# A change to a kernel

A Trainium2 kernel in raw Bass. Each change is traced through the code before it is run; then its result is given, and at the end why.

## The inputs

The reference program's inputs, by name, type and shape:

~~~text
L0_attn_x: float32 [2, 1024, 128]
L0_attn_Wq: float32 [128, 128]
L0_attn_Wk: float32 [128, 128]
L0_attn_Wv: float32 [128, 128]
L0_attn_Wo: float32 [128, 128]
L0_attn_Wd: float32 [1, 128]
L0_attn_bd: float32 [1]
L0_attn_out_scale: float32 [1]
L0_ffn_routers: float32 [4, 128, 16]
L0_ffn_W1: float32 [16, 128, 512]
L0_ffn_W2: float32 [16, 512, 128]
L1_attn_W_ctrl: float32 [128, 864]
L1_attn_b_ctrl: float32 [864]
L1_attn_W_block: float32 [64, 2, 2]
L1_attn_qconv_w: float32 [128, 4]
L1_attn_kconv_w: float32 [128, 4]
L1_attn_vconv_w: float32 [128, 4]
L1_attn_rms_m_w: float32 [8]
L1_attn_rms_v_w: float32 [128]
L1_attn_W_out: float32 [256, 128]
L1_attn_b_out: float32 [128]
L1_ffn_router_w: float32 [8, 128]
L1_ffn_router_b: float32 [8]
L1_ffn_expert_w: float32 [8, 128, 128]
L1_ffn_expert_b: float32 [8, 128]
~~~

## The kernel

This version passes the check below. Parts that the changes do not touch are left out, as marked.

~~~python
import math
import concourse.bass as bass
from concourse import mybir
from contextlib import ExitStack
F32 = mybir.dt.float32
BF16 = mybir.dt.bfloat16
I32 = mybir.dt.int32
ALU = mybir.AluOpType
ACT = mybir.ActivationFunctionType
AX_X = mybir.AxisListType.X
def build(nc, ins, out):
    x_in = ins["L0_attn_x"]
    B, S, D = x_in.shape
    P = 128
    N = B * S
    NT = N // P
    TB = S // P
# ... lines 18 to 23 left out
    G = 4
    NG = NT // G
# ... lines 26 to 31 left out
    HD = ins["L1_attn_rms_m_w"].shape[0]
# ... lines 33 to 37 left out
    HS = 2
    HP = H // HS
    DP = D // HS
    CH = P // HS
    C = N // CH
    NC = S // C
    CB = 512 // C
    SB = 512 // DP
    XN = 2 * HD * HP * HD
    QR = 4
# ... lines 48 to 69 stand in the diff
    EXPERTS_AT = {6: 1, 7: 2, 8: 3, 9: 4, 10: 5, 12: 6, 14: 7, 15: 8, 17: 9, 19: 10, **{2 * t - 2: t for t in range(11, NT)}}
    SUMS_AT = {5: 0, 7: 1, 8: 2, 9: 3, 11: 4, 13: 5, 15: 6, 16: 7, 18: 8, 20: 9, **{2 * t + 1: t for t in range(10, NT - 2)},
               2 * NT - 2: NT - 2, 2 * NT - 1: NT - 1}
# ... lines 73 to 84 stand in the diff
    with ExitStack() as ctx:
        def sb(name, shape, dt=F32):
            return ctx.enter_context(nc.sbuf_tensor(name, shape, dt))
        def sem(name):
            return ctx.enter_context(nc.semaphore(name))
        PS = ctx.enter_context(nc.psum_tensor("PS", [P, 8, 512], F32))
        W1s = sb("W1s", [P, E * FF])
        W2s = sb("W2s", [P, E * FC * D])
        xres = sb("xres", [P, NT, D])
        xrow = sb("xrow", [P, NT, XW])
        xcur = xrow[:, :, 0:D]
        xT = sb("xT", [P, N])
        slotbuf = sb("slotbuf", [P, 4 * S])
        blank = slotbuf[:, 0:NS * XW].rearrange("p (t d) -> p t d", d=XW)
        qT = sb("qT", [P, N])
        kT = sb("kT", [P, N])
        vtok = sb("vtok", [P, NT, D])
# ... lines 102 to 104 left out
        ident = sb("ident", [P, P])
# ... lines 106 to 110 left out
        after = sb("after", [P, P])
# ... lines 112 to 129 left out
        mx = sb("mx", [P, NT])
# ... lines 131 to 157 left out
        cosb = sb("cosb", [P, S])
# ... lines 159 to 163 left out
        obias = sb("obias", [P, D])
# ... lines 165 to 170 left out
        wo_m = sb("wo_m", [P, D])
        wo_v = sb("wo_v", [P, D])
        headsel = sb("headsel", [P, H])
        headmean = sb("headmean", [P, H])
# ... lines 175 to 181 stand in the diff
        abraw = sb("abraw", [P, C, 2 * HP])
        ab = sb("ab", [P, C, 2 * HP])
        nstd = wraw[:, :, :].rearrange("p n d -> p (n d)").rearrange("p (n m) -> p n m", n=2)
        scratch = plane_tmp[:, :]
        vprod = wT[:, :, :].rearrange("p n d -> p (n d)")[:, 0:8 * VC].rearrange("p (r i q c) -> p r i q c", r=2, i=2, q=2)
        yprod = scratch[:, 0:4 * VC].rearrange("p (r i c) -> p r i c", r=2, i=2)
        ysum = scratch[:, 4 * VC:6 * VC].rearrange("p (r c) -> p r c", r=2)
        mpair = scratch[:, 6 * VC:6 * VC + 4 * VP].rearrange("p (r i c) -> p r i c", r=2, i=2)
# ... lines 190 to 192 left out
        y0 = sb("y0", [P, 2, VC])
# ... lines 194 to 196 left out
        U = 2 * S
# ... lines 198 to 203 left out
        sinp = kp
# ... lines 205 to 207 left out
        Mt = mpl.rearrange("p r i (t c) -> p r i t c", t=VL)
        Zt = zneg.rearrange("p r (t c) -> p r t c", t=VL)
# ... lines 210 to 218 left out
        keys = PS[:, 7, 0:KB * DP].rearrange("p (t h i) -> p t h i", t=KB, h=HP)
        pred = PS[:, 7, KB * DP:KB * DP + 2 * HD * HP].rearrange("p (c h) -> p c h", h=HP)
        aX = u[2][:, 0:XN].rearrange("p (c h i) -> p c h i", h=HP, i=HD)
        qXw = [v.rearrange("p (i n) -> p i n", i=HD)
               for v in (u[3][:, 0:XN], u[3][:, XN:2 * XN], u[1][:, XN:2 * XN], u[2][:, XN:2 * XN])]
        qX = [v.rearrange("p i (c h) -> p c h i", h=HP) for v in qXw]
# ... lines 225 to 239 stand in the diff
        osq = wdec[:, :, :].rearrange("p b t -> p (b t)")
        ostd = ex[:, :, :].rearrange("p t e -> p (t e)")
        oinv = rt[:, :, :].rearrange("p t e -> p (t e)")
        oinvx = u[0]
        mT = u[1]
        selT = abraw[:, :, :].rearrange("p t h -> p (t h)")
        def part_rows(q):
            return slice(q * DP, (q + 1) * DP)
# ... lines 248 to 256 left out
        dve_seq = sem("dve_seq")
# ... lines 258 to 329 left out
        r_ready = sem("r_ready")
        rT_mm = sem("rT_mm")
        rT_ev = sem("rT_ev")
        trans_mm = sem("trans_mm")
        trans_ev = sem("trans_ev")
        qt0_ready = sem("qt0_ready")
        bd_ready = sem("bd_ready")
        s0_ready = sem("s0_ready")
# ... lines 338 to 344 stand in the diff
        ysum_mm = sem("ysum_mm")
        ysum_ev = sem("ysum_ev")
# ... lines 347 to 365 stand in the diff
        oinv_ready = sem("oinv_ready")
        oinvx_ready = sem("oinvx_ready")
        oinv_tr = sem("oinv_tr")
        m_ready = sem("m_ready")
# ... lines 370 to 385 left out
        def _(sp):
            for g in range(NG):
                sp.dma_start(xres[:, g * G:(g + 1) * G, :], x_tiles[:, g * G:(g + 1) * G, :]).then_inc(ld_x[g], 16)
# ... lines 389 to 415 left out
            def vector_part():
                for b in range(B):
                    half = slice(b * D // 2, (b + 1) * D // 2)
# ... lines 419 to 424 left out
            def matrix_part():
                for q in range(HS):
                    for j in range(HD):
                        rows = q * DP + j * HP
# ... lines 429 to 432 left out
            for l in range(L):
                def load_tile(i, c):
# ... lines 435 to 442 left out
                    if l + 1 < L:
                        to, rows = (xs_tiles[l + 1][:, k, :], blank[:, k, :]) if isinstance(k, int) else \
# ... lines 445 to 454 left out
                for g in range(NG):
                    tt = slice(g * G, (g + 1) * G)
                    sp.dma_start(xcur[:, tt, :], y_tiles[:, tt, :]).then_inc(ld_tok[g], 16)
# ... lines 458 to 466 left out
            for n, g in enumerate(ORDER):
                sp.wait_ge(x3_ready, n + 1)
                sp.dma_start(out_tiles[:, g * G:(g + 1) * G, :], xres[:, g * G:(g + 1) * G, :]).then_inc(st_out, 16)
            sp.wait_ge(st_out, 16 * NG)
        @block.gpsimd
        def _(pool):
            seq = [0]
            def step(ins_):
                seq[0] += 1
                ins_.then_inc(pool_seq, 1)
                pool.wait_ge(pool_seq, seq[0])
# ... lines 478 to 508 left out
            for i in range(HD):
                step(pool.affine_select(out=head3, in_=head3, compare_op=ALU.not_equal, fill=1.0,
                                        base=-HP * i, pattern=[[-DP, HS], [-1, HP]], channel_multiplier=1))
            step(pool.tensor_scalar(headmean[:, :], headof[:, :], 1.0 / HD, None, ALU.mult))
            step(pool.memset(headin[:, :], 0.0))
            for i in range(P // HP):
                step(pool.affine_select(out=headin[:, :], in_=headin[:, :], compare_op=ALU.not_equal, fill=1.0,
                                        base=-HP * i, pattern=[[-1, HP]], channel_multiplier=1))
            step(pool.memset(perm[:, :], 0.0))
            perm4 = perm[:, :].rearrange("p (j i h) -> p j i h", j=JP, h=HP)
# ... lines 519 to 527 stand in the diff
            pool.wait_ge(consts1, 1)
            for l in range(L):
# ... lines 530 to 577 left out
            def vec_fill(stride):
                if stride == 4:
                    n, m, z = VQ, mpair[:, :, :, 0::2], zpair[:, :, 0::2]
                else:
                    n, m, z = VP, Mt[:, :, :, VL - 1, 0::2], Zt[:, :, VL - 1, 0::2]
                step(pool.tensor_tensor(yprod[:, :, :, 0:n], m, y0[:, :, 0::stride].unsqueeze(1).to_broadcast([P, 2, 2, n]), ALU.mult))
                step(pool.tensor_tensor(ysum[:, :, 0:n], yprod[:, :, 0, 0:n], yprod[:, :, 1, 0:n], ALU.add))
                return pool.tensor_tensor(y0[:, :, stride // 2::stride], ysum[:, :, 0:n], z, ALU.add)
# ... lines 586 to 608 left out
            for t in range(C):
# ... lines 610 to 612 left out
                pool.tensor_tensor(qX[t % QR], X[(t + 1) % 2], Qc[:, t, :, :].unsqueeze(1).to_broadcast([P, 2 * HD, HP, HD]),
                                   ALU.mult).then_inc(r_ready, 1)
# ... lines 615 to 626 left out
                elif t == 4 + VSTEPS:
                    m, z = Mt[:, :, :, VL - 1, :], Zt[:, :, VL - 1, :]
                    step(vec_join(m[:, :, :, 1::2], z[:, :, 1::2], m[:, :, :, 0::2], z[:, :, 0::2], mpair, zpair, VP, ALU.add))
                elif t == 5 + VSTEPS:
                    step(vec_join(mpair[:, :, :, 1::2], zpair[:, :, 1::2], mpair[:, :, :, 0::2], zpair[:, :, 0::2], mquad, zquad, VQ,
                                  ALU.add))
                    step(pool.memset(y0[:, :, 0], 0.0))
# ... lines 634 to 664 stand in the diff
            def step(ins_):
                seq[0] += 1
                ins_.then_inc(dve_seq, 1)
                dve.wait_ge(dve_seq, seq[0])
            def mark(ins_):
                seq[0] += 1
                ins_.then_inc(dve_seq, 1)
                return seq[0]
            def norm_mean(n, g):
# ... lines 674 to 676 left out
                else:
                    dve.wait_ge(ld_tok[g], 16 * L)
                    dve.wait_ge(attn_added, B * (TB // G))
# ... lines 680 to 750 left out
            def attention(b):
                for j in reversed(range(TB)):
# ... lines 753 to 759 left out
                    bank = 2 * (n % 2)
# ... lines 761 to 836 left out
            def bank():
# ... lines 838 to 924 left out
            for t in range(C):
# ... lines 926 to 929 left out
                if t == 0:
                    pred_t = mark(dve.tensor_copy(pred[:, T_, :], Kc[:, 0, :, :].rearrange("p h i -> p i h")))
                    pred_r = mark(dve.tensor_scalar(pred[:, R_, :], v, -1.0, None, ALU.mult))
                    dve.wait_ge(dve_seq, pred_t)
                    outer_t = mark(dve.tensor_tensor(outer[0], pred[:, T_, :].unsqueeze(3).to_broadcast([P, HD, HP, HD]),
                                                     bkey, ALU.mult))
                    dve.wait_ge(dve_seq, loaded)
                else:
                    dve.wait_ge(x_new, 2 * t)
                    prod_r = mark(dve.tensor_tensor(prodR, x[:, R_, :, :], key, ALU.mult))
                    dve.wait_ge(dve_seq, prod_t)
                    pred_t = mark(dve.tensor_reduce(pred[:, T_, :], prodT, AX_X, ALU.add))
                    dve.wait_ge(dve_seq, prod_r)
                    sum_r = mark(dve.tensor_reduce(pred[:, R_, :], prodR, AX_X, ALU.add))
                    dve.wait_ge(dve_seq, pred_t)
                    outer_t = mark(dve.tensor_tensor(outer[0], pred[:, T_, :].unsqueeze(3).to_broadcast([P, HD, HP, HD]),
                                                     bkey, ALU.mult))
                    dve.wait_ge(dve_seq, sum_r)
# ... lines 948 to 954 left out
                dve.wait_ge(dve_seq, outer_t)
                dve.wait_ge(ax_ready, t + 1)
                if t >= 2:
                    dve.wait_ge(r_ready, t - 1)
                dve.tensor_tensor(xn[:, T_, :, :], aX[:, T_, :, :], outer[0], ALU.subtract).then_inc(x_new, 1)
                dve.wait_ge(dve_seq, pred_r)
                outer_r = mark(dve.tensor_tensor(outer[1], pred[:, R_, :].unsqueeze(3).to_broadcast([P, HD, HP, HD]),
                                                 bkey, ALU.mult))
                if t < C - 1:
                    if (t + 1) % KB == 0:
                        loaded = next_keys(t + 1)
                        dve.wait_ge(dve_seq, loaded)
                    dve.wait_ge(x_new, 2 * t + 1)
                    prod_t = mark(dve.tensor_tensor(prodT, xn[:, T_, :, :],
# ... lines 969 to 991 stand in the diff
            dve.wait_ge(trans_ev, 4)
            for b in range(B):
                dve.tensor_tensor(BD[:, 0, b, :, :].rearrange("p c (i h) -> p c i h", h=HP),
# ... lines 995 to 1004 stand in the diff
                src = PS[:, half, :].rearrange("p (c t) -> p c t", t=C)
                cc = slice(half * (CH // NG), (half + 1) * (CH // NG))
                dve.tensor_tensor(oT[:, half * 512:(half + 1) * 512].rearrange("p (c t) -> p c t", t=C), src,
                                  olocT[:, :, cc].rearrange("p t c -> p c t"), ALU.add).then_inc(o_ready, 1)
            def lengths(n):
                half = ORDER[n]
                dve.wait_ge(ostd_ready, n + 1)
                dve.reciprocal(oinv[:, half * G * H:(half + 1) * G * H],
                               ostd[:, half * G * H:(half + 1) * G * H]).then_inc(oinv_ready, 1)
            def normed(n):
                half = ORDER[n]
                dve.wait_ge(o_ready, n + 1)
                dve.wait_ge(oinv_tr, n + 1)
                cols = slice(half * 512, (half + 1) * 512)
                dve.scalar_tensor_tensor(out=mT[:, cols], in0=oT[:, cols], scalar=wmcol[:, 0:1], in1=PS[:, half, :],
                                         op0=ALU.mult, op1=ALU.mult).then_inc(m_ready, 1)
            def result(n):
                half = ORDER[n]
# ... lines 1023 to 1068 stand in the diff
        @block.scalar
        def _(act):
            def norm_squares(n, g):
                act.wait_ge(centred, n * NG + g + 1)
                act.activation(xT[:, g * 512:(g + 1) * 512].rearrange("p (t d) -> p t d", t=G),
                               xcur[:, g * G:(g + 1) * G, :], ACT.Square).then_inc(squared, 1)
            def norm_roots(n, g):
                tt = slice(g * G, (g + 1) * G)
                act.wait_ge(ln_var, n * NG + g + 1)
                act.activation(stat[:, 2, tt], stat[:, 1, tt], ACT.Sqrt).then_inc(ln_std, 1)
            def tokens_T(l, g):
                act.wait_ge(xt_tr, l * NG + g + 1)
                act.activation(xT[:, g * 512:(g + 1) * 512], PS[:, g % 2, :], ACT.Copy).then_inc(xt_ready, 1)
# ... lines 1082 to 1086 left out
            def qkv():
                for n in range(3 * NG):
                    act.wait_ge(qkv_mm, n + 1)
                    bank = PS[:, 5 + n % 3, :]
# ... lines 1091 to 1095 left out
                    act.activation(dst, bank, ACT.Copy).then_inc(qkv_ready, 1)
            def attention(b):
                for j in reversed(range(TB)):
# ... lines 1099 to 1102 left out
                    act.activation(wdec[:, n % 2, 0:w], dist[:, S - w:S], ACT.Exp,
                                   scale=ldec[:, 2, b * TB + j:b * TB + j + 1]).then_inc(decay_w, 1)
                act.wait_ge(ret_mm, (b + 1) * TB)
                for h in range(S // 512):
                    if b:
                        act.wait_ge(proj_mm, b * (TB // G))
                    act.activation(retT[:, h * 512:(h + 1) * 512], PS[:, 4 + h, :], ACT.Copy).then_inc(ret_ev, 1)
            def tile_act(l, i, c):
# ... lines 1111 to 1117 left out
                if c >= 2:
# ... lines 1119 to 1123 left out
                    act.activation(yring[:, r, :], PS[:, 4 + c % 2, 0:D], ACT.Copy,
                                   scale=slot_w[:, r:r + 1]).then_inc(y_ev, 1)
# ... lines 1126 to 1147 left out
            def bank():
# ... lines 1149 to 1151 left out
            def plane(n, dst, func):
                by_chunk = dst.rearrange("p (t c) -> p c t", t=VL)
                for h in range(S // 512):
                    act.activation(by_chunk[:, h * 512 // VL:(h + 1) * 512 // VL, :], bank().rearrange("p (c t) -> p c t", t=VL),
                                   func, bias=pbias[:, n:n + 1]).then_inc(pa_ev, 1)
# ... lines 1157 to 1159 left out
            def first_tap(n):
                act.wait_ge(pads, 1)
                act.activation(post[n].rearrange("p (b t) -> p b t", b=B), pre[:, n, :, 0:S], ACT.Copy,
                               scale=taps[:, n, 0:1]).then_inc(tap_ready, 1)
# ... lines 1164 to 1194 left out
            act.activation(cosp, angp, ACT.Sin, scale=0.5).then_inc(sincos, 1)
            act.activation(sinp, angp, ACT.Sin).then_inc(sincos, 1)
# ... lines 1197 to 1206 left out
            for g in range(NG):
                act.activation(Vc[:, g * SB:(g + 1) * SB, :, :].rearrange("p t h i -> p (t h i)"), bank(), ACT.Copy).then_inc(pa_ev, 1)
# ... lines 1209 to 1218 left out
            def reads_evac(g):
# ... lines 1220 to 1223 left out
                bank = PS[:, g % READ_BANKS, :].rearrange("p (t q c) -> p q t c", t=G, q=HS)
# ... lines 1225 to 1228 left out
            def expert_scale(n):
# ... lines 1230 to 1232 left out
                act.wait_ge(y1_mm, t + 1)
                act.wait_ge(sel_ready, 1)
                for e in range(n % 2 * (E1 // 2), (n % 2 + 1) * (E1 // 2)):
                    o = act.activation(scaled[:, t % 2, e, :], PS[:, 4 + e // 4, e % 4 * D:(e % 4 + 1) * D], ACT.Copy,
                                       scale=sel[:, t, e:e + 1])
                if n % 2:
                    o.then_inc(y1_ev, 1)
            for t in range(C):
# ... lines 1241 to 1245 left out
                if 2 <= t < 2 + NG:
                    g = t - 2
                    act.wait_ge(gate_mm, g + 1)
                    act.activation(gate[:, g * G:(g + 1) * G, :].rearrange("p t d -> p (t d)"), PS[:, 6, :],
                                   ACT.Sigmoid).then_inc(gate_ev, 1)
# ... lines 1251 to 1255 left out
                if t == SELT_AT:
                    act.wait_ge(selT_mm, 1)
                    act.activation(selT, PS[:, 1, :], ACT.Copy).then_inc(selT_ev, 1)
            for n in range(2):
                act.wait_ge(trans_mm, 2 + n)
# ... lines 1261 to 1279 stand in the diff
                act.activation(osq[:, half * 512:(half + 1) * 512], oT[:, half * 512:(half + 1) * 512],
                               ACT.Square).then_inc(osq_ready, 1)
            def roots(n):
                half = ORDER[n]
                act.wait_ge(oms_mm, n + 1)
                act.activation(ostd[:, half * G * H:(half + 1) * G * H], PS[:, half, 0:G * H], ACT.Sqrt,
                               bias=eps_col[:, 0:1]).then_inc(ostd_ready, 1)
            def spread(n):
                half = ORDER[n]
                act.wait_ge(oinv_ready, n + 1)
                act.activation(oinvx[:, half * 512:(half + 1) * 512].rearrange("p (n j h) -> p n j h", j=HD, h=HP),
                               oinv[:, half * G * H:(half + 1) * G * H].rearrange("p (n h) -> p n h", h=HP)
                               .unsqueeze(2).to_broadcast([P, G * HS, HD, HP]), ACT.Copy).then_inc(oinvx_ready, 1)
            def blocks(g):
                if g >= 2:
                    for b in range(B):
                        act.wait_ge(scan_mm[b], CG * (g - 1) - 1)
                for h in range(HP):
# ... lines 1298 to 1331 stand in the diff
                roots(n)
                spread(n)
        @block.tensor
        def _(pe):
# ... lines 1336 to 1355 left out
            def ranks(l, g):
                pe.wait_ge(hot_ready, l * NG + g + 1)
                tiles = range(g * G, (g + 1) * G)
# ... lines 1359 to 1369 left out
            def qkv():
                pe.wait_ge(w_ready, 1)
                for n in range(3 * NG):
                    if n >= 3:
                        pe.wait_ge(qkv_ready, n - 2)
                    bank = PS[:, 5 + n % 3, :]
# ... lines 1376 to 1547 left out
            def experts(t):
# ... lines 1549 to 1553 left out
                m.then_inc(y1_mm, 1)
            def expert_sum(t):
                pe.wait_ge(y1_ev, t + 1)
                g, n = t // G, t % G
                if t == 0:
                    pe.wait_ge(selT_ev, 1)
                    pe.wait_ge(ld_ebias, 16 * G)
                    pe.wait_ge(gate_ev, NG)
                if n == 0 and g:
                    pe.wait_ge(ysum_ev, g)
# ... lines 1564 to 1567 left out
            def transitions():
                pe.wait_ge(x_new, 2 * C)
# ... lines 1570 to 1573 left out
                o.then_inc(trans_mm, 1)
                pe.wait_ge(rT_ev, C // G - 1)
                for n in range(2):
                    for i in range(4):
                        o = pe.transpose(PS[part_rows(0), 2 + n, i * P:(i + 1) * P],
                                         x.rearrange("p c h i -> p (c h) i")[:, 0:DP, n * 4 + i], ident[:, :])
                    o.then_inc(trans_mm, 1)
# ... lines 1581 to 1589 stand in the diff
                if t % G == 0 and g >= READ_BANKS:
                    pe.wait_ge(rT_ev, g - READ_BANKS + 1)
                elif t % G == 0 and g == 1:
                    pe.wait_ge(selT_ev, 1)
                pe.wait_ge(r_ready, t + 1)
# ... lines 1595 to 1601 left out
            for t in range(C):
# ... lines 1603 to 1609 left out
                if t < NG:
                    if t:
                        pe.wait_ge(gate_ev, t)
# ... lines 1613 to 1622 left out
                    expert_sum(SUMS_AT[t])
                if t:
# ... lines 1625 to 1662 stand in the diff
                for t in range(G):
                    tt = half * G + t
                    m = pe.matmul(PS[:, half, t * H:(t + 1) * H], osq[:, tt * P:(tt + 1) * P], headmean[:, :],
                                  start=True, stop=True)
                m.then_inc(oms_mm, 1)
            def turn(n):
                half = ORDER[n]
                pe.wait_ge(oinvx_ready, n + 1)
                for t in range(G):
# ... lines 1672 to 1720 stand in the diff
        "L0_attn_out_scale", "L0_ffn_routers", "L0_ffn_W1", "L0_ffn_W2", "L1_attn_W_ctrl", "L1_attn_b_ctrl",
        "L1_attn_W_block", "L1_attn_qconv_w", "L1_attn_kconv_w", "L1_attn_vconv_w", "L1_attn_rms_m_w",
# ... lines 1723 to 1744 left out
~~~

## The check

Each version is built for the chip and then run in the instruction-level simulator with its race detector on. The run must end, and the outputs must be finite and agree with the reference within bounds. A version can fail by a data race, a semaphore race, a deadlock, NaN or inf, wrong values, a read of memory that it has not written, or a refusal by the build. The simulator fills memory that was never written with NaN and refuses most reads of bytes that still belong to an earlier tile.

## Change 1, to the kernel above

~~~diff
--- before.py
+++ after.py
@@ -48,22 +48,19 @@
     JP = P // DP
     CG = 4
     LOGIT_BANKS = (2, 5, 6, 7)
-    CS, SR = 2, 4
     KB = 4
     READ_BANKS = 2
-    NCS = NC // CS
     VL = 16
     VC = S // VL
     VP = VC // 2
     ORDER = (0, 2, 1, 3)
-    LAG = 3
     VQ = VP // 2
-    VFINAL = 2
-    VADD = VFINAL + 2 * (3 + B) + 1
-    VSUM, VINV = VADD + 1, VADD + 4
-    VPROJ = VINV + 1
-    READS_AT = NC // 2 + LAG + 1
-    LEN_AT, TURN_AT = READS_AT + 2, READS_AT + 5
+    VT = 4
+    VPIECES = VL // VT
+    QB = 4
+    READS_AT = NC // 2 + 1
+    SQUARES_AT, LEN_AT, TURN_AT, NORM_AT = READS_AT + 2, READS_AT + 4, READS_AT + 6, READS_AT + 8
+    VMS_AT = NC - 6
     ROUTE_AT = 1
     HALVES_AT = {4: (0, 1), 6: (2, 3), 7: (4, 5), 8: (6, 7), 15: (14, 15), 20: (20, 21),
                  **{t: (t - 1,) for t in range(9, 15)}, **{t: (t,) for t in range(16, 20)}, **{t: (t + 1,) for t in range(21, C - 1)}}
@@ -73,12 +70,12 @@
     SELT_AT = 4
     BK_AT = 2
     VSTEPS = C - 12
-    VPER = 3
+    VPER = 4
     U_EV = 5 * NG + 3 * 2
     V_EV = U_EV + NG
     C_EV = V_EV + 2 * 2
     assert B * NC * HS == P and B * (D // 2) == P and OFF[-1] == NCTRL
-    assert VPROJ + 2 * NG < NC and TURN_AT + 2 < NC
+    assert NORM_AT + 2 < VMS_AT + 3 < NC
     assert D == P and (NS - PRE) % UT == 0 and PRE > R and B + 1 < L
     xs_dram = [nc.dram_tensor(f"sorted_x{l}", [NS * P, XW], F32, kind="Internal") for l in range(L)]
     y_dram = nc.dram_tensor("results", [N + NS * P, D], F32, kind="Internal")
@@ -175,7 +172,7 @@
         headof = sb("headof", [P, H])
         headin = sb("headin", [P, HP])
         perm = sb("perm", [P, P])
-        seqmean = sb("seqmean", [P, B])
+        vmean = sb("vmean", [P, 1])
         eps_col = sb("eps_col", [P, 1])
         eps_kq = sb("eps_kq", [P, 1])
         ones_row = sb("ones_row", [1, P])
@@ -225,15 +222,14 @@
         qeffT = u[4].rearrange("p (t c) -> p t c", t=C)
         olocT = swt[:, :, :].rearrange("p b (t c) -> p (b t) c", c=CH)
         PT = qT[:, 0:HD * CH].rearrange("p (i c) -> p i c", i=HD)
-        QT = qT[:, HD * CH:2 * HD * CH].rearrange("p (j c) -> p j c", j=HD)
         QT0 = u[2][:, 0:HD * CH].rearrange("p (q m c) -> p q m c", q=HS, c=CH)
-        Sall = kT[:, 0:HD * CH].rearrange("p (c j) -> p c j", j=HD)
+        Sbd = [v.rearrange("p (c m) -> p c m", m=DP) for v in (vtok[:, :, :].rearrange("p t d -> p (t d)"), xT[:, :])]
+        Qps = PS[:, 7, :].rearrange("p (j c) -> p c j", c=CH)
         BD = u[3][:, U // 2:U // 2 + 2 * B * CG * DP].rearrange("p (n b c m) -> p n b c m", n=2, b=B, c=CG)
-        BDS = u[3][:, 0:SR * B * CS * DP].rearrange("p (n b c m) -> p n b c m", n=SR, b=B, c=CS)
         gate = u[5].rearrange("p (t d) -> p t d", d=D)
-        vproj = u[6].rearrange("p (t d) -> p t d", d=D)
+        gbias = u[6].rearrange("p (t d) -> p t d", d=D)
         vT = u[7].rearrange("p (b t) -> p b t", b=B)
-        vsq = slotbuf[:, 0:U].rearrange("p (r t) -> p r t", r=2)
+        vsq = slotbuf[:, 0:U].rearrange("p (b t) -> p b t", b=B)
         vstd, vinv = mx[:, :].rearrange("p (b t) -> p b t", b=B), first
         scaled = u[6].rearrange("p (n e o) -> p n e o", n=2, e=E1)
         oT = u[2]
@@ -338,7 +334,6 @@
         z_ready = sem("z_ready")
         scan_mm = [sem(f"scan_mm{b}") for b in range(B)]
         s_ready = [sem(f"s_ready{b}") for b in range(B)]
-        bds_ready = sem("bds_ready")
         corr_mm = sem("corr_mm")
         y1_mm = sem("y1_mm")
         y1_ev = sem("y1_ev")
@@ -347,19 +342,19 @@
         o_ready = sem("o_ready")
         planes_ready = sem("planes_ready")
         vec_done = sem("vec_done")
-        v_ready = sem("v_ready")
+        v_dve = sem("v_dve")
+        v_pool = sem("v_pool")
+        vbc_mm = sem("vbc_mm")
+        vn_ready = sem("vn_ready")
+        bd_pool = sem("bd_pool")
         vsq_ready = sem("vsq_ready")
         vms_mm = sem("vms_mm")
         vstd_ready = sem("vstd_ready")
         vinv_ready = sem("vinv_ready")
-        vp_mm = sem("vp_mm")
-        vp_ev = sem("vp_ev")
         gate_mm = sem("gate_mm")
         gate_ev = sem("gate_ev")
-        vadd_ready = sem("vadd_ready")
         xg_ready = sem("xg_ready")
         bd_first = sem("bd_first")
-        bds_last = sem("bds_last")
         osq_ready = sem("osq_ready")
         oms_mm = sem("oms_mm")
         ostd_ready = sem("ostd_ready")
@@ -519,9 +514,7 @@
             step(pool.affine_select(out=perm4, in_=perm4, compare_op=ALU.not_equal, fill=1.0,
                                     base=0, pattern=[[-DP, JP], [-1, HD], [-HD, HP]], channel_multiplier=1))
             step(pool.memset(sel[:, :, :], 0.0))
-            step(pool.memset(seqmean[:, :], 0.0))
-            for b in range(B):
-                step(pool.memset(seqmean[b * P // B:(b + 1) * P // B, b:b + 1], 1.0 / D))
+            step(pool.memset(vmean[:, :], 1.0 / D))
             step(pool.memset(eps_col[:, :], 1e-6))
             step(pool.memset(eps_kq[:, :], 1e-12))
             pool.memset(ones_row[:, :], 1.0).then_inc(consts1, 1)
@@ -634,31 +627,49 @@
                 elif t > 5 + VSTEPS:
                     for k in range(VPER * (t - 6 - VSTEPS), min(VPER * (t - 5 - VSTEPS), VQ - 1)):
                         vec_start(k)
-            pool.wait_ge(r_ready, C)
-            step(pool.memset(Sall[:, 0:1, :], 0.0))
-            pool.memset(Sall[:, NC:NC + 1, :], 0.0).then_inc(s0_ready, 1)
-            step(vec_fill(4))
-            vec_fill(2).then_inc(vec_done, 1)
-            def result_base(n):
+                    if t == C - 2:
+                        step(vec_fill(4))
+                    elif t == C - 1:
+                        vec_fill(2).then_inc(vec_done, 1)
+                        pool.wait_ge(vec_done, 1)
+            pool.wait_ge(y1_mm, NT)
+            step(pool.memset(Sbd[0][:, 0, :], 0.0))
+            pool.memset(Sbd[1][:, 0, :], 0.0).then_inc(s0_ready, 1)
+            def blocks(g):
+                for b in range(B):
+                    pool.wait_ge(scan_mm[b], CG * (g - 1) - 1)
+                    pool.tensor_tensor(BD[:, g % 2, b, :, :].rearrange("p c (i h) -> p c i h", h=HP),
+                                       PT[:, :, b * NC + g * CG:b * NC + (g + 1) * CG].rearrange("p i c -> p c i").unsqueeze(3)
+                                       .to_broadcast([P, CG, HD, HP]),
+                                       headin[:, :].unsqueeze(1).unsqueeze(1).to_broadcast([P, CG, HD, HP]),
+                                       ALU.mult).then_inc(bd_pool, 1)
+                pool.wait_ge(bd_pool, B * (g // 2))
+            tv = cosb[:, :].rearrange("p (t c) -> p t c", t=VL)
+            def vec_part(i):
+                return step(pool.tensor_tensor(tv, Mt[:, 1, i, :, :], y0[:, i, :].unsqueeze(1).to_broadcast([P, VL, VC]), ALU.mult))
+            def vec_last(b):
+                rows = slice(b * P // B, (b + 1) * P // B)
+                pool.tensor_tensor(vT[P // 2:P, b, :].rearrange("p (c t) -> p t c", t=VL),
+                                   Zt[rows, 1, :, :], tv[rows, :, :], ALU.add).then_inc(v_pool, 1)
+                pool.wait_ge(v_pool, b + 1)
+            def gate_bias(n):
                 tt = slice(ORDER[n] * G, (ORDER[n] + 1) * G)
-                pool.wait_ge(vp_ev, n + 1)
-                pool.wait_ge(ysum_ev, NG)
-                pool.wait_ge(gate_ev, NG)
-                step(pool.tensor_tensor(vproj[:, tt, :], vproj[:, tt, :], obias[:, :].unsqueeze(1).to_broadcast([P, G, D]), ALU.add))
-                step(pool.tensor_tensor(vproj[:, tt, :], vproj[:, tt, :], gate[:, tt, :], ALU.mult))
-                pool.tensor_tensor(xres[:, tt, :], xres[:, tt, :], vproj[:, tt, :], ALU.add).then_inc(xg_ready, 1)
-            for g in range(NCS - 1):
-                if g >= SR:
-                    pool.wait_ge(corr_mm, B * CS * (g - SR + 1))
-                for b in range(B):
-                    pool.wait_ge(s_ready[b], CS * (g + 1) - 1)
-                    c0 = b * NC + g * CS
-                    pool.tensor_tensor(BDS[:, g % SR, b, :, :].rearrange("p c (j h) -> p (c j) h", h=HP),
-                                       Sall[:, c0:c0 + CS, :].rearrange("p c j -> p (c j)").unsqueeze(2).to_broadcast([P, CS * HD, HP]),
-                                       headin[:, :].unsqueeze(1).to_broadcast([P, CS * HD, HP]),
-                                       ALU.mult).then_inc(bds_ready, 1)
-            for n in range(NG):
-                result_base(n)
+                step(pool.tensor_tensor(gbias[:, tt, :], gate[:, tt, :], obias[:, :].unsqueeze(1).to_broadcast([P, G, D]), ALU.mult))
+                pool.tensor_tensor(xres[:, tt, :], xres[:, tt, :], gbias[:, tt, :], ALU.add).then_inc(xg_ready, 1)
+            vec_part(0)
+            step(pool.tensor_tensor(Zt[:, 1, :, :], Zt[:, 1, :, :], tv, ALU.add))
+            pool.wait_ge(trans_ev, 4)
+            blocks(2)
+            vec_part(1)
+            vec_last(0)
+            blocks(4)
+            vec_last(1)
+            pool.wait_ge(ysum_ev, NG)
+            pool.wait_ge(gate_ev, NG)
+            gate_bias(0)
+            blocks(6)
+            for n in range(1, NG):
+                gate_bias(n)
         @block.vector
         def _(dve):
             seq = [0]
@@ -969,23 +980,26 @@
                                                     keys[:, (t + 1) % KB, :, :].unsqueeze(1).to_broadcast([P, HD, HP, HD]), ALU.mult))
                 dve.wait_ge(dve_seq, outer_r)
                 dve.tensor_tensor(xn[:, R_, :, :], aX[:, R_, :, :], outer[1], ALU.subtract).then_inc(x_new, 1)
-            def vec_final(n):
-                r, n = n // (3 + B), n % (3 + B)
-                if r == 0 and n == 0:
+            t4 = sinp.rearrange("p (t c) -> p t c", t=VL)
+            def vec_piece(n):
+                k, n = n // 5, n % 5
+                if k == 0 and n == 0:
                     dve.wait_ge(vec_done, 1)
-                t4 = sinp.rearrange("p (t c) -> p t c", t=VL)
+                tq = slice(k * VT, (k + 1) * VT)
                 if n in (0, 2):
-                    i = n // 2
-                    step(dve.tensor_tensor(t4, Mt[:, r, i, :, :], y0[:, i, :].unsqueeze(1).to_broadcast([P, VL, VC]), ALU.mult))
-                elif n == 1:
-                    step(dve.tensor_tensor(Zt[:, r, :, :], Zt[:, r, :, :], t4, ALU.add))
-                else:
-                    b = n - 3
-                    rows = slice(b * P // B, (b + 1) * P // B)
-                    dve.tensor_tensor(vT[r * P // 2:(r + 1) * P // 2, b, :].rearrange("p (c t) -> p t c", t=VL),
-                                      Zt[rows, r, :, :], t4[rows, :, :], ALU.add).then_inc(v_ready, 1)
-                    if b == B - 1:
-                        dve.wait_ge(v_ready, B * (r + 1))
+                    return mark(dve.tensor_tensor(t4[:, tq, :], Mt[:, 0, n // 2, tq, :],
+                                                  y0[:, n // 2, :].unsqueeze(1).to_broadcast([P, VT, VC]), ALU.mult))
+                if n == 1:
+                    return mark(dve.tensor_tensor(Zt[:, 0, tq, :], Zt[:, 0, tq, :], t4[:, tq, :], ALU.add))
+                b = n - 3
+                rows = slice(b * P // B, (b + 1) * P // B)
+                dve.tensor_tensor(vT[0:P // 2, b, :].rearrange("p (c t) -> p t c", t=VL)[:, tq, :],
+                                  Zt[rows, 0, tq, :], t4[rows, tq, :], ALU.add).then_inc(v_dve, 1)
+                return seq[0]
+            def entering(b, c0, c1):
+                return mark(dve.tensor_tensor(Sbd[b][:, c0:c1, :].rearrange("p c (j h) -> p c j h", h=HP),
+                                              Qps[:, b * NC + c0 - 1:b * NC + c1 - 1, :].unsqueeze(3).to_broadcast([P, c1 - c0, HD, HP]),
+                                              headin[:, :].unsqueeze(1).unsqueeze(1).to_broadcast([P, c1 - c0, HD, HP]), ALU.mult))
             dve.wait_ge(trans_mm, 1)
             dve.tensor_copy(QT0.rearrange("p q m c -> p m q c"),
                             PS[:, 7, :].rearrange("p (m q c) -> p m q c", q=HS, c=CH)).then_inc(qt0_ready, 1)
@@ -995,10 +1009,14 @@
                                   PT[:, :, b * NC:b * NC + CG].rearrange("p i c -> p c i").unsqueeze(3).to_broadcast([P, CG, HD, HP]),
                                   headin[:, :].unsqueeze(1).unsqueeze(1).to_broadcast([P, CG, HD, HP]),
                                   ALU.mult).then_inc(bd_first, 1)
-            dve.wait_ge(trans_ev, 5)
-            dve.wait_ge(s0_ready, 1)
+            dve.wait_ge(trans_mm, 4)
+            dve.wait_ge(y1_mm, NT)
             for b in range(B):
-                dve.tensor_copy(Sall[:, b * NC + 1, :], QT[:, :, b * NC]).then_inc(s_ready[b], 1)
+                dve.tensor_tensor(Sbd[b][:, 1, :].rearrange("p (j h) -> p j h", h=HP),
+                                  Qps[:, b * NC, :].unsqueeze(2).to_broadcast([P, HD, HP]),
+                                  headin[:, :].unsqueeze(1).to_broadcast([P, HD, HP]), ALU.mult).then_inc(s_ready[b], 1)
+            in_place = [entering(b, 2, QB) for b in range(B)]
+            piece = 0
             def reads(n):
                 half = ORDER[n]
                 dve.wait_ge(corr_mm, B * (NC // 2 if half % 2 == 0 else NC))
@@ -1023,46 +1041,46 @@
                 tt = slice(half * G, (half + 1) * G)
                 dve.wait_ge(out_mm, n + 1)
                 dve.wait_ge(xg_ready, n + 1)
-                step(dve.tensor_tensor(xcur[:, tt, :], PS[:, half, :].rearrange("p (t d) -> p t d", t=G), gate[:, tt, :], ALU.mult))
+                bank = half if n < 2 else 2 + n
+                step(dve.tensor_tensor(xcur[:, tt, :], PS[:, bank, :].rearrange("p (t d) -> p t d", t=G), gate[:, tt, :], ALU.mult))
                 dve.tensor_tensor(xres[:, tt, :], xres[:, tt, :], xcur[:, tt, :], ALU.add).then_inc(x3_ready, 1)
+            def unit_vectors(n):
+                dve.wait_ge(vbc_mm, n + 1)
+                b, t0 = n % 2, ORDER[n] % 2 * 512
+                dve.tensor_tensor(vT[:, b, t0:t0 + 512], vT[:, b, t0:t0 + 512], PS[:, 6 + n % 2, :], ALU.mult).then_inc(vn_ready, 1)
             for c in range(1, NC - 1):
                 for b in range(B):
                     dve.wait_ge(scan_mm[b], c)
-                    dve.tensor_tensor(Sall[:, b * NC + c + 1, :], PS[:, 4 + b, 0:HD], QT[:, :, b * NC + c],
-                                      ALU.add).then_inc(s_ready[b], 1)
+                    dve.wait_ge(dve_seq, in_place[b])
+                    dve.tensor_tensor(Sbd[b][:, c + 1, :], PS[:, 4 + b, 0:DP], Sbd[b][:, c + 1, :], ALU.add).then_inc(s_ready[b], 1)
                 if c == 1:
                     expert_sum(NG - 1)
-                elif VFINAL <= c < VADD - 1:
-                    vec_final(c - VFINAL)
-                elif c == VADD:
-                    dve.wait_ge(vsq_ready, 2 * B)
-                    dve.tensor_tensor(vsq[:, 0, :], vsq[:, 0, :], vsq[:, 1, :], ALU.add).then_inc(vadd_ready, 1)
-                elif c == VINV:
-                    dve.wait_ge(vstd_ready, 1)
-                    dve.reciprocal(vinv[:, :], mx[:, :]).then_inc(vinv_ready, 1)
+                if c % QB in (1, 2) and c + QB < NC:
+                    b = c % QB - 1
+                    in_place[b] = entering(b, c // QB * QB + QB, c // QB * QB + 2 * QB)
+                if 2 <= c < 2 + 5 * VPIECES:
+                    dve.wait_ge(dve_seq, piece)
+                    piece = vec_piece(c - 2)
                 for n in range(2):
                     if c == READS_AT + n:
                         reads(n)
                     elif c == LEN_AT + n:
                         lengths(n)
-                    elif c == TURN_AT + n:
+                    elif c == NORM_AT + n:
                         normed(n)
-            g = NCS - 1
-            dve.wait_ge(corr_mm, B * CS * (g - SR + 1))
-            for b in range(B):
-                dve.wait_ge(s_ready[b], NC - 1)
-                c0 = b * NC + g * CS
-                dve.tensor_tensor(BDS[:, g % SR, b, :, :].rearrange("p c (j h) -> p (c j) h", h=HP),
-                                  Sall[:, c0:c0 + CS, :].rearrange("p c j -> p (c j)").unsqueeze(2).to_broadcast([P, CS * HD, HP]),
-                                  headin[:, :].unsqueeze(1).to_broadcast([P, CS * HD, HP]),
-                                  ALU.mult).then_inc(bds_last, 1)
+            dve.wait_ge(vstd_ready, 1)
+            dve.reciprocal(vinv[:, :], mx[:, :]).then_inc(vinv_ready, 1)
             reads(2)
             reads(3)
-            result(0)
-            result(1)
+            unit_vectors(0)
+            unit_vectors(1)
             lengths(2)
             lengths(3)
+            unit_vectors(2)
+            unit_vectors(3)
+            result(0)
             normed(2)
+            result(1)
             normed(3)
             result(2)
             result(3)
@@ -1261,19 +1279,8 @@
                 bank = PS[:, 2 + n, :].rearrange("p (i q c) -> p q i c", q=HS, c=CH)
                 for q in range(HS):
                     act.activation(PT[part_rows(q), 4 * n:4 * n + 4, :], bank[part_rows(0), q, :, :], ACT.Copy).then_inc(trans_ev, 1)
-            act.wait_ge(trans_mm, 4)
-            act.activation(QT.rearrange("p (m j) c -> p j m c", j=JP), PS[:, 0, :].rearrange("p (j m c) -> p j m c", j=JP, c=CH),
-                           ACT.Copy).then_inc(trans_ev, 1)
-            act.wait_ge(trans_ev, 5)
+            act.wait_ge(trans_ev, 4)
             PTb = PT.rearrange("p i (b c) -> p b c i", b=B)
-            def vec_proj(half):
-                act.wait_ge(vp_mm, half + 1)
-                act.wait_ge(vinv_ready, 1)
-                g = ORDER[half]
-                for t in range(g * G, (g + 1) * G):
-                    o = act.activation(vproj[:, t, :], PS[:, 6 + half % 2, t % G * D:(t % G + 1) * D],
-                                       ACT.Copy, scale=vinv[:, t:t + 1])
-                o.then_inc(vp_ev, 1)
             def squares(n):
                 half = ORDER[n]
                 act.wait_ge(o_ready, n + 1)
@@ -1298,34 +1305,26 @@
                     o = act.activation(BD[:, g % 2, :, :, h::HP], PTb[:, :, g * CG:(g + 1) * CG, :],
                                        ACT.Copy, scale=headin[:, h:h + 1])
                 o.then_inc(bd_ready, 1)
-            def vec_square(r):
-                for b in range(B):
-                    act.wait_ge(v_ready, B * r + b + 1)
-                    act.activation(vsq[b * P // B:(b + 1) * P // B, r, :], vT[r * P // 2:(r + 1) * P // 2, b, :],
-                                   ACT.Square).then_inc(vsq_ready, 1)
+            def vec_square(b):
+                act.wait_ge(v_dve, VPIECES * B)
+                act.wait_ge(v_pool, b + 1)
+                act.activation(vsq[:, b, :], vT[:, b, :], ACT.Square).then_inc(vsq_ready, 1)
             blocks(1)
             reads_evac(C // G - 1)
-            blocks(2)
-            vec_square(0)
             blocks(3)
-            vec_square(1)
-            blocks(4)
-            act.wait_ge(vms_mm, 1)
-            act.activation(vstd[:, :], PS[:, 6, 0:NT].rearrange("p (t b) -> p b t", b=B), ACT.Sqrt,
-                           bias=eps_col[:, 0:1]).then_inc(vstd_ready, 1)
             blocks(5)
-            vec_proj(0)
-            blocks(6)
             squares(0)
-            vec_proj(1)
             squares(1)
+            blocks(7)
             roots(0)
             roots(1)
-            vec_proj(2)
             spread(0)
             spread(1)
-            vec_proj(3)
-            blocks(7)
+            vec_square(0)
+            vec_square(1)
+            act.wait_ge(vms_mm, 1)
+            act.activation(vstd[:, :], PS[:, 6, 0:NT].rearrange("p (b t) -> p b t", b=B), ACT.Sqrt,
+                           bias=eps_col[:, 0:1]).then_inc(vstd_ready, 1)
             for n in range(2, NG):
                 squares(n)
             for n in range(2, NG):
@@ -1581,9 +1580,8 @@
                 pe.wait_ge(qt0_ready, 1)
                 for q in range(HS):
                     for j in range(JP):
-                        cols = slice(j * 512 // JP, (j + 1) * 512 // JP)
-                        o = pe.matmul(PS[part_rows(q), 0, cols], perm[:, j * DP:(j + 1) * DP],
-                                      QT0[:, q, :, :].rearrange("p m c -> p (m c)"), start=True, stop=True)
+                        o = pe.matmul(PS[part_rows(q), 7, :].rearrange("p (m j c) -> p m j c", j=JP, c=CH)[:, :, j, :],
+                                      perm[:, j * DP:(j + 1) * DP], QT0[:, q, :, :], start=True, stop=True)
                 o.then_inc(trans_mm, 1)
             def reads(t, part=range(HD)):
                 g = t // G
@@ -1625,38 +1623,32 @@
                     reads(t - 1)
             transitions()
             def correct(b, c):
-                g = c // CS
                 if c == 0 and b == 0:
                     pe.wait_ge(rT_ev, C // G)
-                if c % CS == 0:
-                    if g < NCS - 1:
-                        pe.wait_ge(bds_ready, B * g + b + 1)
-                    else:
-                        pe.wait_ge(bds_last, b + 1)
+                    pe.wait_ge(s0_ready, 1)
                 ch = b * NC + c
                 for q in range(HS):
-                    m = pe.matmul(PS[part_rows(q), ch // CB, (ch % CB) * C:(ch % CB + 1) * C], BDS[part_rows(q), g % SR, b, c % CS, :],
+                    m = pe.matmul(PS[part_rows(q), ch // CB, (ch % CB) * C:(ch % CB + 1) * C], Sbd[b][part_rows(q), c, :],
                                   qeffT[part_rows(q), :, ch], start=True, stop=True)
                 m.then_inc(corr_mm, 1)
-            def vec_squares(tiles):
-                pe.wait_ge(vadd_ready, 1)
-                pe.wait_ge(ysum_ev, NG)
-                for t in tiles:
-                    m = pe.matmul(PS[:, 6, t * B:(t + 1) * B], vsq[:, 0, t * P:(t + 1) * P], seqmean[:, :], start=True, stop=True)
-                if t == TB - 1:
+            def vec_squares(b):
+                pe.wait_ge(vsq_ready, b + 1)
+                if b == 0:
+                    pe.wait_ge(ysum_ev, NG)
+                for t in range(TB):
+                    m = pe.matmul(PS[:, 6, b * TB + t:b * TB + t + 1], vsq[:, b, t * P:(t + 1) * P], vmean[:, :], start=True, stop=True)
+                if b == B - 1:
                     m.then_inc(vms_mm, 1)
-            def vec_proj(n, tiles):
+            def vec_spread(n):
                 if n == 0:
-                    pe.wait_ge(vstd_ready, 1)
+                    pe.wait_ge(vinv_ready, 1)
                 if n >= 2:
-                    pe.wait_ge(vp_ev, n - 1)
+                    pe.wait_ge(vn_ready, n - 1)
                 b = n % 2
-                for t in tiles:
-                    tb = ORDER[n] % 2 * G + t
-                    m = pe.matmul(PS[:, 6 + b, t * D:(t + 1) * D], vT[:, b, tb * P:(tb + 1) * P], wo_v[:, :],
-                                  start=True, stop=True)
-                if t == G - 1:
-                    m.then_inc(vp_mm, 1)
+                for t in range(G):
+                    tb = b * TB + ORDER[n] % 2 * G + t
+                    m = pe.transpose(PS[:, 6 + b, t * P:(t + 1) * P], vinv[:, tb:tb + 1].to_broadcast([P, P]), ident[:, :])
+                m.then_inc(vbc_mm, 1)
             def mean_squares(n):
                 half = ORDER[n]
                 pe.wait_ge(osq_ready, n + 1)
@@ -1672,49 +1664,68 @@
                     tt = half * G + t
                     m = pe.transpose(PS[:, half, t * P:(t + 1) * P], oinvx[:, tt * P:(tt + 1) * P], ident[:, :])
                 m.then_inc(oinv_tr, 1)
+            def project_v(n):
+                b = n % 2
+                pe.wait_ge(vn_ready, n + 1)
+                if n < 2:
+                    pe.wait_ge(m_ready, n + 1)
+                bank = ORDER[n] if n < 2 else 2 + n
+                for t in range(G):
+                    tb = ORDER[n] % 2 * G + t
+                    pe.matmul(PS[:, bank, t * D:(t + 1) * D], vT[:, b, tb * P:(tb + 1) * P], wo_v[:, :], start=True, stop=False)
             def project(n):
                 half = ORDER[n]
                 pe.wait_ge(m_ready, n + 1)
+                bank = half if n < 2 else 2 + n
                 for t in range(G):
                     tt = half * G + t
-                    m = pe.matmul(PS[:, half, t * D:(t + 1) * D], mT[:, tt * P:(tt + 1) * P], wo_m[:, :], start=True, stop=True)
+                    m = pe.matmul(PS[:, bank, t * D:(t + 1) * D], mT[:, tt * P:(tt + 1) * P], wo_m[:, :], start=False, stop=True)
                 m.then_inc(out_mm, 1)
             reads(C - 1, range(0, HD // 2))
-            pe.wait_ge(trans_ev, 5)
+            pe.wait_ge(trans_ev, 4)
             for c in range(1, NC - 1):
                 if c == 1:
                     pe.wait_ge(bd_first, B)
+                elif c % CG == 0 and c // CG % 2:
+                    pe.wait_ge(bd_ready, (c // CG + 1) // 2)
                 elif c % CG == 0:
-                    pe.wait_ge(bd_ready, c // CG)
+                    pe.wait_ge(bd_pool, B * (c // CG // 2))
                 for b in range(B):
                     pe.wait_ge(s_ready[b], c)
                     for q in range(HS):
-                        m = pe.matmul(PS[part_rows(q), 4 + b, 0:HD], BD[part_rows(q), (c // CG) % 2, b, c % CG, :],
-                                      Sall[part_rows(q), b * NC + c, :], start=True, stop=True)
+                        m = pe.matmul(PS[part_rows(q), 4 + b, 0:DP], BD[part_rows(q), (c // CG) % 2, b, c % CG, :],
+                                      Sbd[b][part_rows(q), c, :], start=True, stop=True)
                     m.then_inc(scan_mm[b], 1)
-                    if c >= LAG:
-                        correct(b, c - LAG)
                 if c == 1:
                     reads(C - 1, range(HD // 2, HD))
-                if VSUM <= c < VSUM + 2:
-                    vec_squares(range((c - VSUM) * TB // 2, (c - VSUM + 1) * TB // 2))
-                if VPROJ <= c < VPROJ + 2 * NG:
-                    n, k = (c - VPROJ) // 2, (c - VPROJ) % 2
-                    vec_proj(n, range(k * G // 2, (k + 1) * G // 2))
+                else:
+                    for b in range(B):
+                        correct(b, c - 2)
                 for n in range(2):
-                    if c == READS_AT + 1 + n:
+                    if c == SQUARES_AT + n:
                         mean_squares(n)
-                    elif c == TURN_AT - 1 + n:
+                    elif c == TURN_AT + n:
                         turn(n)
-            for c in range(NC - 1 - LAG, NC):
+                    elif c == VMS_AT + n:
+                        vec_squares(n)
+            for c in range(NC - 3, NC):
                 for b in range(B):
+                    pe.wait_ge(s_ready[b], c)
                     correct(b, c)
-            project(0)
-            project(1)
+            vec_spread(0)
+            vec_spread(1)
             mean_squares(2)
             mean_squares(3)
+            vec_spread(2)
+            vec_spread(3)
             turn(2)
+            project_v(0)
+            project(0)
             turn(3)
+            project_v(1)
+            project(1)
+            project_v(2)
+            project_v(3)
             project(2)
             project(3)
 _INS = ["L0_attn_x", "L0_attn_Wq", "L0_attn_Wk", "L0_attn_Wv", "L0_attn_Wo", "L0_attn_Wd", "L0_attn_bd",
~~~

### Trace

1. Hunks in order.
- Constants: CS, SR, LAG and the V* schedule go. VT, VPIECES, QB, READS_AT, SQUARES_AT, LEN_AT, TURN_AT, NORM_AT, VMS_AT are set; VPER 3→4; a new assert.
- `seqmean` becomes `vmean` [P,1].
- Views: QT, Sall, BDS, vproj go. Sbd sits on vtok and xT, Qps on PSUM bank 7, gbias on u[6]; vsq is now split by b.
- Semaphores: bds_*, v_ready, vp_*, vadd_ready go. v_dve, v_pool, vbc_mm, vn_ready, bd_pool come.
- Pool: vmean memset; vec_fill moves into the scan; Sbd zeroing, even BD blocks, half of the vector part in cosb, gate_bias.
- DVE: vec_piece, entering, in-place state sums in Sbd, unit_vectors, a new tail.
- ACT: the QT copy and vec_proj go; odd blocks only, with `blocks(7)` now ahead of roots and spread; vec_square by b.
- PE: Q goes to bank 7; correct reads Sbd; vec_spread; project_v and project accumulate together; a new schedule.

2. Sizes. The assert `B * NC * HS == P and B * (D // 2) == P`, with D == P, gives B=2; HS=2 gives NC=32. ORDER has four entries, so NG=4, NT=16, N=2048, S=1024, C=32, CH=64, DP=64, HD=HP=8, CB=16. Then READS_AT=17, SQUARES_AT=19, LEN_AT=21, TURN_AT=23, NORM_AT=25, VMS_AT=26. The new assert is 27 < 29 < 32, which holds.

3. Does VPER=4 finish vec_start before the fills? VSTEPS=20. t=26 takes k 0..3, t=27 4..7, t=28 8..11, t=29 12..14; t=30 has an empty range(16,15) and then runs `vec_fill(4)`; t=31 runs `vec_fill(2)`. All 15 starts precede the fills.

4. Bank 7. PE rewrites it only after `pe.wait_ge(qt0_ready, 1)`. The output slice [64,4,64] matches QT0[:, q]. Column m*2+j is the old QT order. DVE reads Qps after `dve.wait_ge(trans_mm, 4)`. The last `entering` is at c=26 (28..31), and c=27 waits on in_place[1]. vec_spread(1) rewrites bank 7 only after vinv_ready, later in the DVE stream, so that reuse is ordered.

5. Sbd. Column 0 is zeroed under `s0_ready`, which correct(0,0) awaits. Column 1 gives s_ready=1. At c the sum writes column c+1 and makes s_ready c+1. First trip c=1: scan needs s_ready 1. Middle c=16: needs 16, and the DVE trip for c=15 gave it. Last c=30: column 31, s_ready=31, awaited by the closing loop over 29..31. Entering runs ahead: c=1 builds 4..7 for b=0, needed at c=3. Earlier readers of xT in the experts are fenced by y1_mm NT; some other users of vtok, xT and cosb are in lines left out.

6. BD slots. Pool builds g=2,4,6 (slot 0) after `scan_mm[b]` ≥ 3, 11, 19; PE asks bd_pool 2, 4, 6. ACT builds g=1,3,5,7 with bd_ready 1..4; PE asks 1, 2, 3, 4 at c=4, 12, 20, 28. The counts agree. ACT's waits for 3, 5, 7 are scan_mm ≥ 7, 15, 23. The value 23 needs a closer look, since blocks(7) moved forward.

7. Does reads(0) at c=17 hang? It wants corr_mm 32. PE after scan 17 runs correct(b,15), reaching 32, with nothing from DVE trip 17 beyond what precedes. reads(1) at c=18 wants 32 too. Both go through.

8. ACT order is now: blocks(5), squares(0), squares(1), `blocks(7)`, `roots(0)`. Squares get o_ready 1 and 2 from c=17 and 18. PE issues mean_squares(0) and (1) at c=19 and 20, raising oms_mm. ACT cannot reach roots(0) before passing blocks(7), whose wait is `act.wait_ge(scan_mm[b], CG * (g - 1) - 1)` = 23. scan_mm[b] equals c after scan c, so scan 23 must complete.

9. DVE at c=21: after scan_mm 21 it writes Sbd column 22, so s_ready[b]=22. Entering for b=0 and the last vec_piece (c < 22) follow. Then `elif c == LEN_AT + n: lengths(n)` with n=0 executes `dve.wait_ge(ostd_ready, 1)`. Only roots(0) on ACT raises ostd_ready.

10. Can PE get to scan 23 meanwhile? At c=22, `pe.wait_ge(s_ready[b], c)` is met at 22, so scan_mm becomes 22; correct(b,20) runs. At c=23 it wants s_ready 23, incremented only by DVE in its trip c=22. DVE is still in trip 21. Cycle: DVE waits for ostd_ready from ACT, ACT waits for scan_mm 23 from PE, PE waits for s_ready 23 from DVE. No other engine increments these three. The Pool stream ends its blocks(6) at scan_mm ≥ 19 and cannot help. Each wait stands in one engine's own stream, so timing does not alter it.

11. Does the new accumulation hold? project_v issues four matmuls with `start=True, stop=False` into four column ranges of one bank, then project adds with start=False. By the Trainium skill's PSUM page, first_mm clears the written bits over the whole 2 KiB bank on its quadrants. The starts for t=1..3 clear those of the earlier ranges, and only t=3 keeps its bits. project then overwrites ranges 0..2, losing the v part. On the chip that would be wrong values, but it lies after the stop of step 10.

12. Remaining places. vmean sums 128 rows with 1/D, and the (b t) order matches vstd and vinv. gate_bias overwrites u[6] after ysum_ev NG. The new projections for n=2 and 3 use banks 4 and 5 after s_ready 31. vec_last(0) on Pool moves from rows 0..63 to output rows 64..127; the Trainium skill describes native partitions per core, but does not say whether such an offset is refused.

13. Weighing: the three-engine cycle at c=21 to 23 arises on every schedule and comes before the accumulation fault of step 11. No printed operand is clearly refused by the build. The forecast is a deadlock, with DVE held in lengths(0), ACT in blocks(7) and PE at scan 23.

Verdict before the run: it deadlocks (chance of passing: 2 in 100).

### Result

The version deadlocked.

~~~text
DeadlockException: Deadlock detected!
simulate(): machine quiescent with 41 timeline(s) still parked — deadlock:
  core 0 I-10260: parked on SemWait { wait: SyncWait { sync_type: semaphore, id: 208, ant_name: Some("s_ready0"), wait_mode: sem_ge_imm, wait_value: Some(23), wait_reg: None }, receive_overhead_ns: 29 }
  core 0 I-10483: parked on SemWait { wait: SyncWait { sync_type: semaphore, id: 96, ant_name: Some("barrier_Pool_Activation_PE_DVE_SP_gather"), wait_mode: sem_ge_imm, wait_value: Some(4), wait_reg: None }, receive_overhead_ns: 8 }
  core 0 I-5756: parked on SemWait { wait: SyncWait { sync_type: semaphore, id: 233, ant_name: Some("ostd_ready"), wait_mode: sem_ge_imm, wait_value: Some(1), wait_reg: None }, receive_overhead_ns: 7 }
[cut]
~~~

## Trying a fix

Steps 8 to 10 hold: `s_ready0` at 23 is PE's wait, `ostd_ready` at 1 is DVE's in `lengths(0)`; the list is cut before ACT's. `roots` and `spread` must precede `blocks(7)`. Step 11's hidden loss needs each range's two products adjacent.

~~~diff
--- before.py
+++ after.py
@@ -1316,9 +1316,9 @@
             squares(0)
             squares(1)
-            blocks(7)
             roots(0)
             roots(1)
             spread(0)
             spread(1)
+            blocks(7)
             vec_square(0)
             vec_square(1)
@@ -1665,19 +1665,14 @@
                     m = pe.transpose(PS[:, half, t * P:(t + 1) * P], oinvx[:, tt * P:(tt + 1) * P], ident[:, :])
                 m.then_inc(oinv_tr, 1)
-            def project_v(n):
+            def project(n):
+                half = ORDER[n]
                 b = n % 2
                 pe.wait_ge(vn_ready, n + 1)
-                if n < 2:
-                    pe.wait_ge(m_ready, n + 1)
-                bank = ORDER[n] if n < 2 else 2 + n
-                for t in range(G):
-                    tb = ORDER[n] % 2 * G + t
-                    pe.matmul(PS[:, bank, t * D:(t + 1) * D], vT[:, b, tb * P:(tb + 1) * P], wo_v[:, :], start=True, stop=False)
-            def project(n):
-                half = ORDER[n]
                 pe.wait_ge(m_ready, n + 1)
                 bank = half if n < 2 else 2 + n
                 for t in range(G):
                     tt = half * G + t
+                    tb = half % 2 * G + t
+                    pe.matmul(PS[:, bank, t * D:(t + 1) * D], vT[:, b, tb * P:(tb + 1) * P], wo_v[:, :], start=True, stop=False)
                     m = pe.matmul(PS[:, bank, t * D:(t + 1) * D], mT[:, tt * P:(tt + 1) * P], wo_m[:, :], start=False, stop=True)
                 m.then_inc(out_mm, 1)
@@ -1720,11 +1715,7 @@
             vec_spread(3)
             turn(2)
-            project_v(0)
             project(0)
             turn(3)
-            project_v(1)
             project(1)
-            project_v(2)
-            project_v(3)
             project(2)
             project(3)
~~~

`roots(0)` needs only `oms_mm` 1 from PE's trip 19, and `spread(1)` needs `lengths(1)` at trip 22. Scan 23 then proceeds, `blocks(7)` follows, and PE asks `bd_ready` 4 only at 28. Each range now finishes its sum before the next start clears bits. The merged waits, `vn_ready` and `m_ready`, come from DVE lines before the matching `result`. The remaining risk is a race on reused buffers such as `cosb` and `vtok`, whose other users are partly left out. Chance of passing: 77 in 100.

The patched version passed the check.

The pass confirms that the new ACT order removes the cycle, for the check; the patched version was not run on a chip. The merged `project` was not tested alone, and its v products for n=2 and 3 now wait for `m_ready` too, which change 1 did not ask of them. "must precede" is too strong: only `roots(0)` has to precede `blocks(7)`. Nor does step 11's loss need "adjacent" products: by the PSUM page, one start per bank, in `project_v`, would keep the v part on a chip.

## Why change 1 failed

Each engine meets the waits of its own stream in order, so a wait also delays every increment placed behind it. The rule comes from the code. In the passing kernel `blocks(7)` stood after both spreads, and `LEN_AT` was 22, so that DVE raised `s_ready` to 23 at the top of trip 22, before `lengths(0)`. Either of the two keeps this cycle out; change 1 moved `blocks(7)` ahead of `roots(0)` and `LEN_AT` to 21. A chip would hang too: the Trainium skill's page on debugging hangs lists unsatisfiable semaphore waits as a cause.

The trace in hindsight. The forecast before the first run was right, and steps 8 to 10 decided it.

Step 11's second fault was not reached by that run, and the patched version does not have it. That the failing form gives wrong values on a chip was not run, but follows from the zero-region rule that step 11 names.

Step 5 left some other users of `vtok`, `xT` and `cosb` to left-out lines. Step 12 left open whether Pool's row offset is refused. The patched version passed with those lines unchanged, which settles both for the check, not for the chip.

To carry over. When work is moved forward in one engine's stream, compute the value each of its waits needs and list the increments that stand behind that wait. Then check that the engines producing that value need none of those later increments first.
